# A change to a kernel

A Trainium2 kernel in raw Bass. Each change is traced through the code before it is run; then its result is given, and at the end why.

## The inputs

From the reference program:

~~~python
kernel_name = 'mk_vit_tower_d1_tok_img1024_r4_00c221'
~~~

The reference program's inputs, by name, type and shape:

~~~text
x: float32 [64, 3, 84, 84]
L0_tok_pixel_masks: float32 [4, 1, 168, 168]
L0_tok_conv_w: float32 [256, 3, 14, 14]
L0_tok_class_emb: float32 [256]
L0_tok_la_ln_q_g: float32 [256]
L0_tok_la_ln_q_b: float32 [256]
L0_tok_la_wq: float32 [256, 256]
L0_tok_la_ln_kv_g: float32 [256]
L0_tok_la_ln_kv_b: float32 [256]
L0_tok_la_wkv: float32 [256, 512]
L0_tok_la_proj_w: float32 [256, 256]
L0_tok_la_proj_b: float32 [256]
L0_tok_ga_ln_q_g: float32 [256]
L0_tok_ga_ln_q_b: float32 [256]
L0_tok_ga_wq: float32 [256, 256]
L0_tok_ga_ln_kv_g: float32 [256]
L0_tok_ga_ln_kv_b: float32 [256]
L0_tok_ga_wkv: float32 [256, 512]
L0_tok_ga_proj_w: float32 [256, 256]
L0_tok_ga_proj_b: float32 [256]
L0_tok_mod_w: float32 [256, 256]
L0_tok_mod_b: float32 [256]
L0_attn_Wq: float32 [2, 256, 256]
L0_attn_Wk: float32 [2, 256, 256]
L0_attn_Wv: float32 [2, 256, 256]
L0_attn_Wb: float32 [2, 256, 8]
L0_attn_Wo: float32 [2, 256, 256]
L0_attn_onorm_w: float32 [2, 32]
L0_attn_norm1_w: float32 [2, 256]
L0_attn_norm2_w: float32 [2, 256]
L0_attn_Wg: float32 [2, 256, 1408]
L0_attn_Wd: float32 [2, 704, 256]
L0_attn_final_norm_w: float32 [256]
L0_ffn_w_gate: float32 [704, 256]
L0_ffn_w_up: float32 [704, 256]
L0_ffn_w_down: float32 [256, 704]
~~~

## The kernel

This version passes the check below. Parts that the changes do not touch are left out, as marked.

~~~python
from contextlib import ExitStack
import concourse.bass as bass
from concourse import mybir
ALU = mybir.AluOpType
ACT = mybir.ActivationFunctionType
AX = mybir.AxisListType
F32 = mybir.dt.float32
I32 = mybir.dt.int32
P = 128
C = 256
CH = C // P
H = 8
DH = C // H
HP = P // DH
IMGS = 64
SLOTS = 5
NT = IMGS * SLOTS
NW = 4 * IMGS
NP_ = 9
HD = 5
KC, KP = 5, 120
GRP = 3 * P
LAYERS = 2
INTER = 704
FC = 6
HALVES = 2
NG = 20
PJ = 5
NB = NG // 2
EPS_LN, EPS_RMS = 1e-5, 1e-6
SCALE = C ** -0.5
(V_CLS, V_LQG, V_LQB, V_LKG, V_LKB, V_LPB, V_GQG, V_GQB, V_GKG, V_GKB, V_GPB, V_MB, V_N1, V_N2, V_FW,
 V_ON) = (0, 2, 4, 6, 8, 10, 12, 14, 16, 18, 20, 22, 24, 28, 32, 34)
NVEC = 36
T_KV, T_Q, T_PR, T_GQ, T_GKV, T_GP, T_MOD = 0, 1024, 1536, 2048, 2560, 3584, 4096
NTW = 4608
L_Q, L_K, L_VB, L_B, L_O, L_G, L_D = 0, 512, 1024, 1552, 1568, 2080, 4896
NLW = 6432
K_ID, K_BLK, K_AP, K_IC, K_LV, K_L0T = 0, 128, 256, 384, 416, 576
NK = 608
X_BANK, H_BANK = (4, 5, 0), (4, 0, 2)
LEVELS = 5
NBW = INTER // 16
ROUND_HALF = 1.5 * 2 ** 22
TIE_DOWN = 1.0 - 2.0 ** -22
def build(nc, xp, cw_d, vec_d, wt_d, wl_d, wf_d, cst_d, out):
    ctx = ExitStack()
    with ctx:
        def sb(name, shape, dt=F32):
            return ctx.enter_context(nc.sbuf_tensor(name, shape, dt))
# ... lines 51 to 89 left out
        xT = sb("xT", [P, CH, NT])
# ... lines 91 to 94 left out
        sg = cwb[:, 1280:1920].rearrange("p (j n) -> p j n", j=CH)
        rs = cwb[:, 1920:1920 + NT]
        xg = big[0:KP, :].rearrange("p (g k n) -> p g k n", g=6, k=KC)
        apm = big[:, 0:NG * P].rearrange("p (g n) -> p g n", g=NG)
# ... lines 99 to 107 left out
        oT = big[:, 10240:10880].rearrange("p (j n) -> p j n", j=CH)
# ... lines 109 to 112 left out
        bt = pf[:, 3840:4480].rearrange("p (j n) -> p j n", j=CH)
        sf = wf[:, :]
        kh = sf[:, 0:640].rearrange("p (j n) -> p j n", j=CH)
        kbq = sf[:, 640:1920].rearrange("p (a j n) -> p a j n", a=2, j=CH)
        act = sf[:, 1920:3840].rearrange("p (i n) -> p i n", i=FC)
        vf = wt[:, :]
        vs = vf[:, 0:640].rearrange("p (g n) -> p g n", g=NG)
        tb = vf[:, 640:660]
        bv = vf[:, 704:1344].rearrange("p (g n) -> p g n", g=NG)
        tc_ = vf[:, 1344:1984].rearrange("p (g n) -> p g n", g=NG)
        yc = vf[:, 1984:2624].rearrange("p (g n) -> p g n", g=NG)
        uc = vf[:, 2624:3264].rearrange("p (g n) -> p g n", g=NG)
        osb = vf[:, 3264:3904].rearrange("p (g n) -> p g n", g=NG)
        osq = vf[:, 3904:4544].rearrange("p (g n) -> p g n", g=NG)
        oss = sb("oss", [P, NG])
        h1 = sb("h1", [P, 3, C])
        xn = pf[:, 0:3 * C].rearrange("p (t n) -> p t n", t=3)
        stt = sb("stt", [P, 3, 6])
        mv = sb("mv", [P, 3, 2])
        rs3 = sb("rs3", [P, 3])
        xqT = pf[:, 3 * C:3 * C + CH * NT].rearrange("p (c n) -> p c n", c=CH)
        hh = big[:, 0:3 * INTER].rearrange("p (t n) -> p t n", t=3)
        sgu = big[:, 3 * INTER:4 * INTER]
        hqT = big[:, 3072:3072 + FC * NT].rearrange("p (i n) -> p i n", i=FC)
        qa = sb("qa", [P, 2, 48 * 16])
        qs = sb("qs", [P, 3, 48])
        ps = ctx.enter_context(nc.psum_tensor("ps", [P, 8, 512], F32))
        def bank32(b, r):
            return ps[r, b, 0:NT].rearrange("p (g n) -> p g n", n=32)
        def half(x, q, b):
            return x[32 * q:32 * q + 32, NB * b:NB * (b + 1), :].rearrange("p g n -> p (g n)")
        ident = cst[:, K_ID:K_ID + P]
        blk = cst[:, K_BLK:K_BLK + P]
# ... lines 146 to 149 left out
        def tw(at):
            return wt[:, at:at + 512].rearrange("p (c n) -> p c n", c=CH)
        def lw(at, n=C, c=CH):
            return wl[:, at:at + c * n].rearrange("p (c n) -> p c n", c=c)
        wvb = wl[:, L_VB:L_VB + 528].rearrange("p (c j n) -> p c j n", c=CH, j=2)
        wb = lw(L_B, H)
        wg = lw(L_G, 2 * INTER)
        wd = lw(L_D, C, FC)
        once = """sqsum vprod_low cw vecs consts tokw ffnw cwc wkvg ones conv copied squared xsum red_mm red mean_mm centered
            csq var_mm rstd lnq q_mm q kv_mm k_used v_kept stat_mm rk score softmax attn vprod agg aggr_t aggT
            proj_mm loc kvb_mm kvb cls_mm cls_c cls_v cls_n gq_mm u ga_mean ga_c ga_sq ga_var ga_rs ga_n ga_s ga_max
            ga_e ga_sum ga_gv ga_agg ga_proj h0 mod_mm x_mean x_c x_sq x_var x_rs wq wq_t wqT
            zeros fin_sq fin_ms fin_rs fin_y h1_t h1 stats rs3 xn xq xq_t xqT gu_mm gate hh hq hq_t hqT
            out_mm outs stored"""
        EACH = {
            "lwa": 16, "lwb": 16, "x": 4, "n_sq": 2, "n_ms": 2, "n_rs": 4, "h": 4, "k_mm": 1, "q2_mm": 1, "bt_mm": 1,
            "v_mm": 1, "silu": 10, "ss_mm": 2, "rkq": 4, "kq": 5, "wbx": 1, "ap_mm": 3, "ap": 3, "y_mm": 2 * (LEVELS - 1), "pairs": 8, "y": 2 * (LEVELS - 1),
            "z_mm": 2 * (LEVELS - 1), "tp": 2 * (LEVELS - 1), "t": 0, "u1_mm": 2, "u1": 2, "u1_two": 2, "r_mm": 2, "b2": 4, "u2_mm": 2, "u2": 2, "u2_two": 2,
            "o_mm": 2, "osq": 2, "oss": 2, "ors": 2, "on": 1, "o_t": 1, "oT": 3, "wo_mm": 2, "up_mm": FC, "sg": FC,
            "act": FC, "dn_mm": 2,
        }
        S = {n: ctx.enter_context(nc.semaphore("s_" + n)) for n in (*once.split(), *EACH)}
        s_x = [ctx.enter_context(nc.semaphore(f"s_patches{g}")) for g in range(6)]
        s_dq = ctx.enter_context(nc.semaphore("s_quant_step"))
        blk_ = ctx.enter_context(nc.Block())
        def load_layer(sp, l, what):
            if what == 0:
                sp.dma_start(wl[:, 0:L_G], wl_d[l, :, 0:L_G]).then_inc(S["lwa"], 16)
            else:
                sp.dma_start(wl[:, L_G:NLW], wl_d[l, :, L_G:NLW]).then_inc(S["lwb"], 16)
        @blk_.sync
        def _(sp):
# ... lines 182 to 193 left out
            for l in range(1, LAYERS):
                sp.wait_ge(S["wo_mm"], EACH["wo_mm"] * (l - 1) + 2)
                load_layer(sp, l, 0)
                sp.wait_ge(S["dn_mm"], EACH["dn_mm"] * (l - 1) + 2)
# ... lines 198 to 205 left out
        def _(pool):
# ... lines 207 to 209 left out
            for g in range(6):
                pool.wait_ge(s_x[g], 16)
                hf = g // 3
                for a in range(3):
# ... lines 214 to 217 left out
                    if n and not (g % 3 == 0 and a == 1):
                        pool.wait_ge(S["xsum"], n)
                    nc.gpsimd.tensor_tensor(xs[:, hf], old, new, ALU.add).then_inc(S["xsum"], 1)
                    n += 1
            for g in range(6):
# ... lines 223 to 236 left out
            pool.wait_ge(S["wq_t"], 9)
            nc.gpsimd.memset(act[0:64, FC - 1, :], 0.0).then_inc(S["zeros"], 1)
            for l in range(LAYERS):
                pool.wait_ge(S["lwa"], EACH["lwa"] * l + 16)
                if l:
                    pool.wait_ge(S["bt_mm"], l)
                nc.gpsimd.tensor_copy(wbx[:, :, :, :].rearrange("p c h d -> p (c h) d"),
                                      wb.rearrange("p c h -> p (c h)").unsqueeze(2).broadcast_to([P, CH * H, DH])
                                      ).then_inc(S["wbx"], 1)
        def rsqrt(act_, out_, in_, sem, eps, scale=1.0, k=None, layer=None):
            nc.scalar.activation(out_, in_, ACT.Ln, bias=eps, scale=scale).then_inc(S[sem], 1)
            act_.wait_ge(S[sem], k if layer is None else EACH[sem] * layer + k)
            nc.scalar.activation(out_, out_, ACT.Exp, scale=-0.5).then_inc(S[sem], 1)
        @blk_.scalar
        def _(act_):
            nc.scalar.preload_act_table_set("natural_log_exp_and_others")
            def copy_group(g):
                for c in range(CH):
                    i = 2 * g + c
                    act_.wait_ge(S["conv"], i + 1)
                    nc.scalar.copy(pecT[:, c, g * GRP:(g + 1) * GRP], ps[:, i % 4, 0:GRP]).then_inc(S["copied"], 1)
            def square_group(g):
                if g == 3:
                    act_.wait_ge(S["stat_mm"], 1)
                for c in range(CH):
                    act_.wait_ge(S["copied"], 2 * g + c + 1)
                    nc.scalar.activation(sq[:, c, g % 3 * GRP:(g % 3 + 1) * GRP], pecT[:, c, g * GRP:(g + 1) * GRP],
                                         ACT.Square).then_inc(S["squared"], 1)
            copy_group(0)
            square_group(0)
            act_.wait_ge(S["cls_c"], 1)
            nc.scalar.activation(clsv[:, 2:4], clsv[:, 0:2], ACT.Square).then_inc(S["cls_v"], 1)
            copy_group(1)
            square_group(1)
# ... lines 271 to 278 left out
            def red_sq(hf):
                if hf:
                    act_.wait_ge(S["var_mm"], hf)
                act_.wait_ge(S["centered"], hf + 1)
                nc.scalar.activation(redq[:, :, :], redc[:, :, :], ACT.Square).then_inc(S["csq"], 1)
            def red_rs(hf):
                act_.wait_ge(S["var_mm"], hf + 1)
                if hf:
                    act_.wait_ge(S["lnq"], 4 * hf)
                rsqrt(act_, rsr[:, :], ps[:, 5, 128:256], "rstd", EPS_LN, k=2 * hf + 1)
            def q_copy(hf):
                act_.wait_ge(S["q_mm"], hf + 1)
                nc.scalar.copy(q_sb[:, hf, :], ps[:, 5, 256:512]).then_inc(S["q"], 1)
            def rk_half(hf):
                act_.wait_ge(S["stat_mm"], hf + 1)
                rsqrt(act_, rk[:, hf, :], ps[:, 7 - hf, 0:NP_], "rk", EPS_LN, k=2 * hf + 1)
            def keep_v(un):
                hf, uu = divmod(un, 5)
                n = min(2, NP_ - 2 * uu)
                act_.wait_ge(S["kv_mm"], un + 1)
                nc.scalar.copy(v_sb[:, hf, 2 * uu:2 * uu + n, :],
                               ps[:, 2 + un % 2, 0:n * C].rearrange("p (n c) -> p n c", n=n)
                               ).then_inc(S["v_kept"], 1)
# ... lines 302 to 333 left out
            act_.wait_ge(S["softmax"], 3)
            nc.scalar.activation(sc[:, 0], sc[:, 0], ACT.Exp, scale=SCALE).then_inc(S["score"], 1)
            for un in range(5, 10):
                keep_v(un)
            act_.wait_ge(S["softmax"], 8)
            nc.scalar.activation(sc[:, 1], sc[:, 1], ACT.Exp, scale=SCALE).then_inc(S["score"], 1)
            act_.wait_ge(S["ga_c"], 1)
            nc.scalar.activation(lga2[:, :, :], lga[:, :, :], ACT.Square).then_inc(S["ga_sq"], 1)
            act_.wait_ge(S["ga_var"], 1)
            rsqrt(act_, rsg, ps[:, 1, 0:NW], "ga_rs", EPS_LN, k=1)
            act_.wait_ge(S["ga_max"], 2)
            nc.scalar.activation(ge[:, :, :, :], ge[:, :, :, :], ACT.Exp, scale=SCALE).then_inc(S["ga_e"], 1)
            weights_out(0, 6)
            act_.wait_ge(S["x_c"], 1)
            nc.scalar.activation(sqx[:, :, :], xT[:, :, :], ACT.Square).then_inc(S["x_sq"], 1)
            weights_out(6, 9)
            act_.wait_ge(S["x_var"], 1)
            rsqrt(act_, rs[:, :], ps[:, 1, 0:NT], "x_rs", EPS_LN, k=1)
            def norm(l, half):
                act_.wait_ge(S["x"], EACH["x"] * l + 2 + 2 * half)
                nc.scalar.activation(sqx[:, :, :], xT[:, :, :], ACT.Square).then_inc(S["n_sq"], 1)
                act_.wait_ge(S["n_ms"], EACH["n_ms"] * l + half + 1)
                rsqrt(act_, rs[:, :], ps[:, 0, 0:NT], "n_rs", EPS_RMS, k=2 * half + 1, layer=l)
            def layer(l):
# ... lines 358 to 363 left out
                for a in range(2):
                    act_.wait_ge(S["silu"], EACH["silu"] * l + a + 1)
                    nc.scalar.activation(kqsq[:, a], skq[:, a], ACT.Square).then_inc(S["silu"], 1)
                act_.wait_ge(S["bt_mm"], EACH["bt_mm"] * l + 1)
                nc.scalar.activation(bt[:, :, :], ps[:, 5:7, 0:NT], ACT.Tanh, scale=0.5).then_inc(S["silu"], 1)
                act_.wait_ge(S["v_mm"], EACH["v_mm"] * l + 1)
                for pj0, n, src in ((0, 2, ps[:, 7, 0:264]), (2, 2, ps[:, 0, 0:264]), (4, 1, ps[:, 7, 264:396])):
# ... lines 371 to 382 left out
                for lev in range(1, LEVELS):
                    for b in range(2):
                        act_.wait_ge(S["y_mm"], EACH["y_mm"] * l + 2 * (lev - 1) + b + 1)
                        if lev > 1:
                            act_.wait_ge(S["z_mm"], EACH["z_mm"] * l + 2 * (lev - 2) + b + 1)
                        nc.scalar.copy(yc[:, NB * b:NB * (b + 1), :], bank32(4 + b, slice(0, P))).then_inc(S["y"], 1)
                for b in range(2):
                    act_.wait_ge(S["u1_mm"], EACH["u1_mm"] * l + b + 1)
                    nc.scalar.copy(half(uc, 0, b), ps[0:32, 4 + b, 0:NT]).then_inc(S["u1"], 1)
                for b in range(2):
                    act_.wait_ge(S["u2_mm"], EACH["u2_mm"] * l + b + 1)
                    nc.scalar.copy(half(uc, 1, b), ps[32:64, 4 + b, 0:NT]).then_inc(S["u2"], 1)
                for b in range(2):
                    act_.wait_ge(S["o_mm"], EACH["o_mm"] * l + b + 1)
                    nc.scalar.activation(osq[:, NB * b:NB * (b + 1), :].rearrange("p g n -> p (g n)"),
                                         ps[:, 6 + b, 0:NT], ACT.Square).then_inc(S["osq"], 1)
                act_.wait_ge(S["oss"], EACH["oss"] * l + 2)
                rsqrt(act_, oss[:, :], oss[:, :], "ors", EPS_RMS, scale=1.0 / DH, k=1, layer=l)
                norm(l, 1)
                nc.scalar.preload_act_table_set("silu_and_others")
                for i in range(FC):
                    act_.wait_ge(S["up_mm"], EACH["up_mm"] * l + i + 1)
                    if i >= 2:
                        act_.wait_ge(S["act"], EACH["act"] * l + i - 1)
                    if i < FC - 1:
                        nc.scalar.activation(sg[:, i % 2, :], ps[:, i % 3, 0:NT], ACT.Silu).then_inc(S["sg"], 1)
                    else:
                        nc.scalar.activation(sg[64:P, i % 2, :], ps[0:64, i % 3, 0:NT], ACT.Silu).then_inc(S["sg"], 1)
            for l in range(LAYERS):
                layer(l)
                nc.scalar.preload_act_table_set("natural_log_exp_and_others")
            act_.wait_ge(S["x"], EACH["x"] * LAYERS + 2)
            nc.scalar.activation(sqx[:, :, :], xT[:, :, :], ACT.Square).then_inc(S["fin_sq"], 1)
            act_.wait_ge(S["fin_ms"], 1)
            rsqrt(act_, rs[:, :], ps[:, 0, 0:NT], "fin_rs", EPS_RMS, k=1)
# ... lines 418 to 424 left out
            def x_across(p):
                n = P if p < 2 else 64
                act_.wait_ge(S["xq_t"], p + 1)
                nc.scalar.copy(xqT[:, :, P * p:P * p + n],
                               ps[:, X_BANK[p], 0:2 * n].rearrange("p (c n) -> p c n", c=2)).then_inc(S["xqT"], 1)
            def gate(p):
                n = P if p < 2 else 64
                act_.wait_ge(S["gu_mm"], p + 1)
                if p:
                    act_.wait_ge(S["hh"], p)
                b = 4 * (p % 2)
                nc.scalar.activation(sgu[0:n, :].rearrange("p (a n) -> p a n", a=2), ps[0:n, b:b + 2, 0:352],
                                     ACT.Silu).then_inc(S["gate"], 1)
            def h_across(p):
                n = P if p < 2 else 64
                b = H_BANK[p]
                act_.wait_ge(S["hq_t"], p + 1)
                nc.scalar.copy(hqT[:, 0:4, P * p:P * p + n],
                               ps[:, b, 0:4 * n].rearrange("p (k n) -> p k n", k=4)).then_inc(S["hqT"], 1)
                nc.scalar.copy(hqT[:, 4, P * p:P * p + n], ps[:, b + 1, 0:n]).then_inc(S["hqT"], 1)
                nc.scalar.copy(hqT[0:64, 5, P * p:P * p + n], ps[0:64, b + 1, n:2 * n]).then_inc(S["hqT"], 1)
# ... lines 446 to 455 left out
        def _(dve):
            v = nc.vector
            steps = [0]
            def step(ins):
                steps[0] += 1
                ins.then_inc(s_dq, 1)
                dve.wait_ge(s_dq, steps[0])
            def quant_scale(src, k=0):
                p, nb = src.shape[0], src.shape[1] // 16
                am, scl, ri = (qs[0:p, 3 * k + i, 0:nb] for i in range(3))
                step(v.tensor_reduce(am, src.rearrange("p (b n) -> p b n", n=16), AX.X, ALU.max,
                                     apply_absolute_value=True))
                step(v.tensor_scalar(scl, am, 1.0 / 6.0, 1e-12, ALU.mult, ALU.max))
                step(v.reciprocal(ri, scl))
                step(v.tensor_scalar(ri, ri, TIE_DOWN, None, ALU.mult))
            def quant_step(src, k=0):
                p, nb = src.shape[0], src.shape[1] // 16
                r, m = (qa[0:p, 2 * k + i, 0:16 * nb] for i in range(2))
                step(v.tensor_tensor(r.rearrange("p (b n) -> p b n", n=16), src.rearrange("p (b n) -> p b n", n=16),
                                     qs[0:p, 3 * k + 2, 0:nb].unsqueeze(2).broadcast_to([p, nb, 16]), ALU.mult))
                step(v.tensor_scalar(m.bitcast(I32), r.bitcast(I32), 0x7F800000, None, ALU.bitwise_and))
                step(v.tensor_scalar(m, m, 1.0, ROUND_HALF, ALU.max, ALU.mult))
            def quant_round(src, done, k=0):
                p, nb = src.shape[0], src.shape[1] // 16
                r, m = (qa[0:p, 2 * k + i, 0:16 * nb] for i in range(2))
                step(v.tensor_tensor(r, r, m, ALU.add))
                step(v.tensor_tensor(r, r, m, ALU.subtract))
                v.tensor_tensor(src.rearrange("p (b n) -> p b n", n=16), r.rearrange("p (b n) -> p b n", n=16),
                                qs[0:p, 3 * k + 1, 0:nb].unsqueeze(2).broadcast_to([p, nb, 16]), ALU.mult
                                ).then_inc(S[done], 1)
                dve.wait_ge(S[done], quantized.setdefault(done, 0) + 1)
                quantized[done] += 1
            def quantize(src, done):
                quant_scale(src)
                quant_step(src)
                quant_round(src, done)
            def weights(piece, part):
                src = wf[:, piece * INTER:(piece + 1) * INTER]
                if part == 0:
                    if piece == 0:
                        dve.wait_ge(S["ffnw"], 16)
                    quant_scale(src)
                elif part == 1:
                    quant_step(src)
                else:
                    quant_round(src, "wq")
            quantized = {}
            dve.wait_ge(S["cw"], 16)
            v.tensor_reduce(cmean[:, :], cw[:, :, :], AX.X, ALU.add).then_inc(S["cwc"], 1)
            dve.wait_ge(S["cwc"], 1)
            v.tensor_scalar(cmean[:, :], cmean[:, :], 1.0 / C, None, ALU.mult).then_inc(S["cwc"], 1)
            dve.wait_ge(S["cwc"], 2)
            v.tensor_tensor(cwc[:, :, :], cw[:, :, :], cmean[:, :].unsqueeze(2).broadcast_to([KP, KC, C]),
# ... lines 509 to 522 left out
            dve.wait_ge(S["cls_n"], 2)
            v.tensor_tensor(clsv[:, 6:8], clsv[:, 6:8], vec[:, V_GQB:V_GQB + 2], ALU.add).then_inc(S["cls_n"], 1)
            for piece in range(1):
                for part in range(3):
# ... lines 527 to 533 left out
            def red_a(hf):
                cols = slice(hf * P, (hf + 1) * P)
                dve.wait_ge(S["red_mm"], hf + 1)
                v.tensor_scalar(redT[:, :, cols], ps[:, 4, 0:C].rearrange("p (c n) -> p c n", c=2), 1.0 / NP_, None,
                                ALU.mult).then_inc(S["red"], 1)
            def red_b(hf):
                cols = slice(hf * P, (hf + 1) * P)
                dve.wait_ge(S["mean_mm"], hf + 1)
                dve.wait_ge(S["red"], hf + 1)
                v.tensor_tensor(redc[:, :, :], redT[:, :, cols],
                                ps[:, 5, 0:P].unsqueeze(1).broadcast_to([P, CH, P]), ALU.subtract
                                ).then_inc(S["centered"], 1)
            def red_c(hf):
                dve.wait_ge(S["rstd"], 2 * hf + 2)
                dve.wait_ge(S["centered"], hf + 1)
                if hf:
                    dve.wait_ge(S["q_mm"], hf)
                for c in range(CH):
                    v.scalar_tensor_tensor(lnq[:, c, :], redc[:, c, :], vec[:, V_LQG + c:V_LQG + c + 1], rsr[:, :],
                                           ALU.mult, ALU.mult).then_inc(S["lnq"], 1)
                dve.wait_ge(S["lnq"], 4 * hf + 2)
                for c in range(CH):
                    v.tensor_scalar(lnq[:, c, :], lnq[:, c, :], vec[:, V_LQB + c:V_LQB + c + 1], None,
                                    ALU.add).then_inc(S["lnq"], 1)
            ku = [0]
            def k_signal(ins):
                ku[0] += 1
                ins.then_inc(S["k_used"], 1)
            def scores_bias(hf):
                dve.wait_ge(S["q"], hf + 1)
                dve.wait_ge(S["kvb"], 1)
                if ku[0]:
                    dve.wait_ge(S["k_used"], ku[0])
                else:
                    dve.wait_ge(S["u"], 3)
                k_signal(v.tensor_tensor(prod[:, 0, :], q_sb[:, hf, :], kvb[:, 0:C], ALU.mult))
                dve.wait_ge(S["k_used"], ku[0])
                k_signal(v.tensor_reduce(qkb[:, hf, :], prod[:, 0, :].rearrange("p (h d) -> p h d", h=H), AX.X,
                                         ALU.add))
            def scores(un):
                hf, uu = divmod(un, 5)
                n = min(2, NP_ - 2 * uu)
                dve.wait_ge(S["kv_mm"], un + 1)
                dve.wait_ge(S["k_used"], ku[0])
                v.tensor_tensor(prod[:, 0:n, :], ps[:, un % 2, 0:n * C].rearrange("p (n c) -> p n c", n=n),
                                q_sb[:, hf, :].unsqueeze(1).broadcast_to([P, n, C]), ALU.mult
                                ).then_inc(S["k_used"], 1)
                ku[0] += 1
                dve.wait_ge(S["k_used"], ku[0])
                k_signal(v.tensor_reduce(sc[:, hf, 2 * uu:2 * uu + n, :].rearrange("p n h -> p (n h)"),
                                         prod[:, 0:n, :].rearrange("p n (h d) -> p (n h) d", h=H), AX.X, ALU.add))
            def softmax_a(hf):
                def nh(x):
                    return x.unsqueeze(1).broadcast_to([P, NP_, H])
# ... lines 588 to 600 left out
                def nh(x):
                    return x.unsqueeze(1).broadcast_to([P, NP_, H])
# ... lines 603 to 630 left out
            def local(hf):
                dve.wait_ge(S["aggr_t"], hf + 1)
                if hf:
                    dve.wait_ge(S["proj_mm"], hf)
                v.tensor_copy(aggT[:, :, :], ps[:, 4, 0:C].rearrange("p (c n) -> p c n", c=2)).then_inc(S["aggT"], 1)
                dve.wait_ge(S["proj_mm"], hf + 1)
                cols = slice(hf * P, (hf + 1) * P)
                for c in range(CH):
                    v.scalar_tensor_tensor(locT[:, c, cols], ps[:, 5, c * P:(c + 1) * P],
                                           vec[:, V_LPB + c:V_LPB + c + 1], redT[:, c, cols], ALU.add, ALU.add
                                           ).then_inc(S["loc"], 1)
# ... lines 642 to 697 left out
            for c in range(CH):
                v.tensor_scalar(lga[:, c, :], lga[:, c, :], vec[:, V_GKB + c:V_GKB + c + 1], None,
                                ALU.add).then_inc(S["ga_n"], 1)
            gs = ps[:, 2, :].rearrange("p (j w t) -> p j w t", j=CH, w=4)
            gvp = ps[:, 3, :].rearrange("p (j w t) -> p j w t", j=CH, w=4)
            dve.wait_ge(S["ga_s"], 1)
            v.tensor_reduce(gmx[:, :, :], gs.rearrange("p j w t -> p j t w"), AX.X, ALU.max).then_inc(S["ga_max"], 1)
            dve.wait_ge(S["ga_max"], 1)
            v.tensor_tensor(ge[:, :, :, :], gs, gmx[:, :, :].unsqueeze(2).broadcast_to([P, CH, 4, IMGS]),
                            ALU.subtract).then_inc(S["ga_max"], 1)
            dve.wait_ge(S["mod_mm"], 1)
            for j in range(CH):
                v.tensor_scalar(hT0[:, j, 0:NW], ps[:, 6, j * NW:(j + 1) * NW], vec[:, V_MB + j:V_MB + j + 1], None,
                                ALU.add).then_inc(S["h0"], 1)
            dve.wait_ge(S["ga_e"], 1)
            v.tensor_reduce(gsum[:, :, :], ge[:, :, :, :].rearrange("p j w t -> p j t w"), AX.X, ALU.add
# ... lines 714 to 726 left out
            for j in range(CH):
                v.tensor_scalar(hT0[:, j, NW:NT], ps[:, 7, j * IMGS:(j + 1) * IMGS], vec[:, V_CLS + j:V_CLS + j + 1],
                                vec[:, V_GPB + j:V_GPB + j + 1], ALU.add, ALU.add).then_inc(S["h0"], 1)
            dve.wait_ge(S["x_mean"], 1)
            dve.wait_ge(S["h0"], 4)
# ... lines 732 to 735 left out
            for c in range(CH):
                v.tensor_tensor(xT[:, c, :], xT[:, c, :], rs[:, :], ALU.mult).then_inc(S["x"], 1)
            def normed(l, half, at):
                dve.wait_ge(S["n_rs"], EACH["n_rs"] * l + 2 * half + 2)
                dve.wait_ge(S["x"], EACH["x"] * l + 2 + 2 * half)
                for c in range(CH):
                    w = vec[:, at + 2 * l + c:at + 2 * l + c + 1]
                    v.scalar_tensor_tensor(hT[:, c, :], xT[:, c, :], w, rs[:, :], ALU.mult, ALU.mult
                                           ).then_inc(S["h"], 1)
            def layer(l):
                normed(l, 0, V_N1)
                dve.wait_ge(S["silu"], EACH["silu"] * l + 10)
                v.scalar_tensor_tensor(bv[:, :, :], tb.unsqueeze(2).broadcast_to([P, NG, DH]), 1.0, vs[:, :, :],
                                       ALU.add, ALU.mult).then_inc(S["kq"], 1)
                dve.wait_ge(S["rkq"], EACH["rkq"] * l + 2)
                v.tensor_tensor(kh[:, :, :], skq[:, 0], rkq[:, 0], ALU.mult).then_inc(S["kq"], 1)
# ... lines 752 to 755 left out
                v.tensor_tensor(kbq[:, 1], skq[:, 1], rkq[:, 1], ALU.mult).then_inc(S["kq"], 1)
                v.tensor_copy(ttc[:, :, :], ic.unsqueeze(1).broadcast_to([P, NG, 32])).then_inc(S["kq"], 1)
                def pairs(b):
                    g = slice(NB * b, NB * (b + 1))
                    m = cst[:, K_L0T:K_L0T + 32].bitcast(I32)
                    dve.wait_ge(S["ap"], EACH["ap"] * l + 2 + b)
                    for q in range(4):
                        r = slice(32 * q, 32 * q + 32)
                        v.copy_predicated(ttc[r, g, :], m[r, :].unsqueeze(1).broadcast_to([32, NB, 32]),
                                          apm[r, g, 32 * (q % 2):32 * (q % 2) + 32]).then_inc(S["pairs"], 1)
                    dve.wait_ge(S["pairs"], EACH["pairs"] * l + 4 * b + 4)
                    v.transpose(tc_[:, g, :].rearrange("p g n -> p (g n)"),
                                ttc[:, g, :].rearrange("p g n -> p (g n)")).then_inc(S["t"], 1)
# ... lines 769 to 779 left out
                for lev in range(1, LEVELS):
                    m = cst[:, K_LV + 32 * lev:K_LV + 32 * lev + 32].bitcast(I32)
                    for b in range(2):
                        g = slice(NB * b, NB * (b + 1))
                        dve.wait_ge(S["z_mm"], EACH["z_mm"] * l + 2 * (lev - 1) + b + 1)
                        v.copy_predicated(tc_[:, g, :], m.unsqueeze(1).broadcast_to([P, NB, 32]),
                                          bank32(6 + b, slice(0, P))).then_inc(S["tp"], 1)
                        dve.wait_ge(S["tp"], EACH["tp"] * l + 2 * (lev - 1) + b + 1)
                        v.transpose(ttc[:, g, :].rearrange("p g n -> p (g n)"),
                                    tc_[:, g, :].rearrange("p g n -> p (g n)")).then_inc(S["t"], 1)
                for b in range(2):
                    dve.wait_ge(S["u1_mm"], EACH["u1_mm"] * l + b + 1)
                    v.tensor_copy(half(uc, 2, b), ps[64:96, 4 + b, 0:NT]).then_inc(S["u1_two"], 1)
                for b in range(2):
                    dve.wait_ge(S["r_mm"], EACH["r_mm"] * l + b + 1)
                    for a in range(2):
                        q = 2 * a + 1
                        v.tensor_tensor(half(bv, q, b), half(bv, q, b), ps[32 * q:32 * q + 32, 6 + b, 0:NT], ALU.add
                                        ).then_inc(S["b2"], 1)
                for b in range(2):
                    dve.wait_ge(S["u2_mm"], EACH["u2_mm"] * l + b + 1)
                    v.tensor_copy(half(uc, 3, b), ps[96:128, 4 + b, 0:NT]).then_inc(S["u2_two"], 1)
                for b in range(2):
                    dve.wait_ge(S["osq"], EACH["osq"] * l + b + 1)
                    g = slice(NB * b, NB * (b + 1))
                    v.tensor_reduce(oss[:, g], osq[:, g, :], AX.X, ALU.add).then_inc(S["oss"], 1)
                dve.wait_ge(S["ors"], EACH["ors"] * l + 2)
                v.tensor_tensor(osb[:, :, :].rearrange("p (a g) n -> p a g n", a=2),
                                ps[:, 6:8, 0:NT].rearrange("p a (g n) -> p a g n", n=32),
                                oss[:, :].rearrange("p (a g) -> p a g", a=2).unsqueeze(3).broadcast_to([P, 2, NB, DH]),
                                ALU.mult).then_inc(S["on"], 1)
                dve.wait_ge(S["o_t"], EACH["o_t"] * l + 1)
                onw = vec[:, V_ON + l:V_ON + l + 1]
                for p in range(3):
                    src = (ps[:, 2 * 0 + 1, :].rearrange("p (s j n) -> p s j n", s=2, j=2)[:, p] if p < 2 else
                           ps[:, 2, 0:P].rearrange("p (j n) -> p j n", j=2))
                    v.tensor_scalar(oT[:, :, P * p:min(P * p + P, NT)], src, onw, None, ALU.mult
                                    ).then_inc(S["oT"], 1)
                for j in range(CH):
                    dve.wait_ge(S["wo_mm"], EACH["wo_mm"] * l + j + 1)
                    v.tensor_tensor(xT[:, j, :], xT[:, j, :], ps[:, 3 + j, 0:NT], ALU.add).then_inc(S["x"], 1)
                normed(l, 1, V_N2)
                for i in range(FC):
                    dve.wait_ge(S["sg"], EACH["sg"] * l + i + 1)
                    r = slice(0, P) if i < FC - 1 else slice(64, P)
                    b = 3 + i % 3 if i < FC - 1 else i % 3
                    v.tensor_tensor(act[r, i, :], sg[r, i % 2, :], ps[r, b, 0:NT], ALU.mult).then_inc(S["act"], 1)
                for j in range(CH):
                    dve.wait_ge(S["dn_mm"], EACH["dn_mm"] * l + j + 1)
                    v.tensor_tensor(xT[:, j, :], xT[:, j, :], ps[:, 6 + j, 0:NT], ALU.add).then_inc(S["x"], 1)
            for l in range(LAYERS):
                layer(l)
            dve.wait_ge(S["fin_rs"], 2)
# ... lines 833 to 836 left out
            dve.wait_ge(S["fin_y"], 2)
            v.tensor_tensor(hT0[:, :, :], hT0[:, :, :], xT[:, :, :], ALU.add).then_inc(S["fin_y"], 1)
            dve.wait_ge(S["h1"], 2)
            for p in range(3):
# ... lines 841 to 867 left out
        def _(pe):
            mm = nc.tensor.matmul
            def norm_sum(out_, src, weights):
                for c in range(CH):
                    last = mm(out_, weights, src[:, c], start=(c == 0), stop=(c == CH - 1))
                return last
            def conv(g):
                pe.wait_ge(s_x[g], 16)
                for c in range(CH):
                    i = 2 * g + c
                    if i >= 4:
                        pe.wait_ge(S["copied"], i - 3)
                    for k in range(KC):
                        last = mm(ps[:, i % 4, 0:GRP], cwc[:, k, c * P:(c + 1) * P], xg[:, g, k, :],
                                  start=(k == 0), stop=(k == KC - 1))
                    last.then_inc(S["conv"], 1)
            def red(hf):
                pe.wait_ge(S["xsum"], 8 * hf + 8)
                if hf:
                    pe.wait_ge(S["red"], hf)
                for c in range(CH):
                    for k in range(KC):
                        last = mm(ps[:, 4, c * P:(c + 1) * P], cw[:, k, c * P:(c + 1) * P], xs[:, hf, k, :],
                                  start=(k == 0), stop=(k == KC - 1))
                last.then_inc(S["red_mm"], 1)
            def red_mean(hf):
                pe.wait_ge(S["red"], hf + 1)
                if hf:
                    pe.wait_ge(S["q"], hf)
                norm_sum(ps[:, 5, 0:P], redT[:, :, hf * P:(hf + 1) * P], ones[:, :]).then_inc(S["mean_mm"], 1)
            def red_var(hf):
                pe.wait_ge(S["csq"], hf + 1)
                norm_sum(ps[:, 5, P:2 * P], redq[:, :, :], ones[:, :]).then_inc(S["var_mm"], 1)
            def query(hf):
                pe.wait_ge(S["lnq"], 4 * hf + 4)
                for c in range(CH):
                    last = mm(ps[:, 5, C:2 * C], lnq[:, c, :], tw(T_Q)[:, c, :], start=(c == 0), stop=(c == CH - 1))
                last.then_inc(S["q_mm"], 1)
            def stat(hf):
                pe.wait_ge(S["sqsum"], 3 * hf + 3)
                for t in range(NP_):
                    last = mm(ps[:, 7 - hf, t:t + 1], sq[:, 0, t * P:(t + 1) * P], ones[:, 0:1],
                              start=True, stop=True)
                last.then_inc(S["stat_mm"], 1)
# ... lines 912 to 924 left out
            K_AT = [2 + 2 * (un + 1) + (4 if un >= 5 else 0) for un in range(10)]
# ... lines 926 to 928 left out
            pe.wait_ge(S["vecs"], 16)
            norm_sum(ps[:, 7, 0:1], vec[:, V_CLS:V_CLS + 2].unsqueeze(2), ones[:, :]).then_inc(S["cls_mm"], 1)
            conv(1)
            pe.wait_ge(S["cls_v"], 1)
            norm_sum(ps[:, 7, 8:9], clsv[:, 2:4].unsqueeze(2), ones[:, :]).then_inc(S["cls_mm"], 1)
            pe.wait_ge(S["tokw"], 16)
            for c in range(CH):
# ... lines 936 to 969 left out
            def to_channels(hf):
                pe.wait_ge(S["agg"], 3 * hf + 3)
                if hf:
                    pe.wait_ge(S["aggT"], hf)
                else:
                    pe.wait_ge(S["red"], 2)
                for c in range(CH):
                    last = nc.tensor.transpose(ps[:, 4, c * P:(c + 1) * P], agg[:, c * P:(c + 1) * P], ident)
                last.then_inc(S["aggr_t"], 1)
            def project(hf):
                pe.wait_ge(S["aggT"], hf + 1)
                if hf:
                    pe.wait_ge(S["loc"], 2 * hf)
                else:
                    pe.wait_ge(S["q"], 2)
                for j in range(CH):
                    for c in range(CH):
                        last = mm(ps[:, 5, j * P:(j + 1) * P], tw(T_PR)[:, c, j * P:(j + 1) * P], aggT[:, c, :],
                                  start=(c == 0), stop=(c == CH - 1))
                last.then_inc(S["proj_mm"], 1)
# ... lines 990 to 1054 left out
            def norm(l, half):
                pe.wait_ge(S["n_sq"], EACH["n_sq"] * l + half + 1)
                norm_sum(ps[:, 0, 0:NT], sqx[:, :, :], ones[:, :]).then_inc(S["n_ms"], 1)
            def keep_clock(bank, n):
                for _ in range(n):
                    mm(ps[:, bank, 0:NT], ones[:, :], cst[:, 0:NT], start=True, stop=True)
            def project_to(bank, w, j):
                for c in range(CH):
                    last = mm(ps[:, bank, 0:NT], w(c, j), hT[:, c, :], start=(c == 0), stop=(c == CH - 1))
                return last
            def layer(l):
# ... lines 1066 to 1133 left out
                def solve(rows, b):
                    for g in range(NB * b, NB * (b + 1)):
                        for q in rows:
                            r = slice(32 * q, 32 * q + 32)
                            last = mm(ps[r, 4 + b, 32 * (g % NB):32 * (g % NB) + 32], ttc[r, g, :],
                                      bv[r, g, :], start=True, stop=True)
                    return last
# ... lines 1141 to 1144 left out
                for b in range(2):
                    pe.wait_ge(S["u1"], EACH["u1"] * l + b + 1)
                    pe.wait_ge(S["u1_two"], EACH["u1_two"] * l + b + 1)
                    for g in range(NB * b, NB * (b + 1)):
                        for a in range(2):
                            last = mm(ps[64 * a + 32:64 * a + 64, 6 + b, 32 * (g % NB):32 * (g % NB) + 32],
                                      apm[64 * a:64 * a + 32, g, 32:64], uc[64 * a:64 * a + 32, g, :],
                                      start=True, stop=True)
                    last.then_inc(S["r_mm"], 1)
                for b in range(2):
                    pe.wait_ge(S["b2"], EACH["b2"] * l + 2 * b + 2)
                    solve((1, 3), b).then_inc(S["u2_mm"], 1)
                for b in range(2):
                    pe.wait_ge(S["u2"], EACH["u2"] * l + b + 1)
                    pe.wait_ge(S["u2_two"], EACH["u2_two"] * l + b + 1)
                    if b == 0:
                        pe.wait_ge(S["b2"], EACH["b2"] * (l + 1))
                    for g in range(NB * b, NB * (b + 1)):
                        for a in range(2):
                            r = slice(64 * a, 64 * a + 64)
                            last = mm(ps[r, 6 + b, 32 * (g % NB):32 * (g % NB) + 32], apm[r, g, 64:P], uc[r, g, :],
                                      start=True, stop=True)
                    last.then_inc(S["o_mm"], 1)
                keep_clock(5, 5)
                pe.wait_ge(S["on"], EACH["on"] * l + 1)
                for pj in range(PJ):
                    o_ = ps[:, 1, P * pj:P * pj + P] if pj < 4 else ps[:, 2, 0:P]
                    last = nc.tensor.transpose(o_, osb[:, 4 * pj:4 * pj + 4, :].rearrange("p g n -> p (g n)"), ident)
                last.then_inc(S["o_t"], 1)
                keep_clock(5, 2)
                pe.wait_ge(S["oT"], EACH["oT"] * l + 3)
                for j in range(CH):
                    for c in range(CH):
                        last = mm(ps[:, 3 + j, 0:NT], lw(L_O)[:, c, j * P:(j + 1) * P], oT[:, c, :],
                                  start=(c == 0), stop=(c == CH - 1))
                    last.then_inc(S["wo_mm"], 1)
                keep_clock(5, 2)
                norm(l, 1)
                keep_clock(5, 4)
                pe.wait_ge(S["lwb"], 16 * l + 16)
                pe.wait_ge(S["h"], EACH["h"] * l + 4)
                pe.wait_ge(S["n_rs"], EACH["n_rs"] * l + 3)
                for i in range(FC):
                    if i >= 3:
                        pe.wait_ge(S["act"], EACH["act"] * l + i - 2)
                    if i < FC - 1:
                        project_to(i % 3, lambda c, j: wg[:, c, i * P:(i + 1) * P], 0)
                        last = project_to(3 + i % 3, lambda c, j: wg[:, c, 640 + i * P:640 + (i + 1) * P], 0)
                    else:
                        last = project_to(i % 3, lambda c, j: wg[:, c, 1280:1408], 0)
                    last.then_inc(S["up_mm"], 1)
                pe.wait_ge(S["on"], EACH["on"] * l + 1)
                pe.wait_ge(S["zeros"], 2)
                for j in range(CH):
                    for i in range(FC):
                        if j == 0:
                            pe.wait_ge(S["act"], EACH["act"] * l + i + 1)
                        last = mm(ps[:, 6 + j, 0:NT], wd[:, i, j * P:(j + 1) * P], act[:, i, :],
                                  start=(i == 0), stop=(i == FC - 1))
                    last.then_inc(S["dn_mm"], 1)
            for l in range(LAYERS):
                layer(l)
            pe.wait_ge(S["fin_sq"], 1)
            norm_sum(ps[:, 0, 0:NT], sqx[:, :, :], ones[:, :]).then_inc(S["fin_ms"], 1)
# ... lines 1209 to 1235 left out
            for p in range(3):
                n = P if p < 2 else 64
                pe.wait_ge(S["hq"], p + 1)
                pe.wait_ge(S["hh"], min(p + 2, 3))
                for k in range(FC):
                    w = min(P, INTER - k * P)
# ... lines 1242 to 1269 left out
def kernel(**inputs):
# ... lines 1271 to 1273 left out
    def a(name):
        return np.asarray(inputs[name])
    def rows(w, chunks):
        return w.reshape(chunks, P, -1).transpose(1, 0, 2).reshape(P, -1)
# ... lines 1278 to 1284 left out
    def vector(w):
        return w.reshape(CH, P).T
# ... lines 1287 to 1292 left out
    cols += [np.tile(a("L0_attn_onorm_w")[l], HP)[:, None] for l in range(LAYERS)]
# ... lines 1294 to 1310 left out
    for name, arr in arrays.items():
        arrays[name] = np.ascontiguousarray(arr)
        args.append(nc.dram_tensor(name, arr.shape, F32, kind="ExternalInput").ap())
    out = nc.dram_tensor("out", (IMGS, SLOTS, C), F32, kind="ExternalOutput").ap()
# ... lines 1315 to 1318 left out
~~~

## The check

Each version is built for the chip and then run in the instruction-level simulator with its race detector on. The run must end, and the outputs must be finite and agree with the reference within bounds. A version can fail by a data race, a semaphore race, a deadlock, NaN or inf, wrong values, a read of memory that it has not written, or a refusal by the build. The simulator fills memory that was never written with NaN and refuses most reads of bytes that still belong to an earlier tile.

## Change 1, to the kernel above

~~~diff
--- before.py
+++ after.py
@@ -122,9 +122,8 @@
         tc_ = vf[:, 1344:1984].rearrange("p (g n) -> p g n", g=NG)
         yc = vf[:, 1984:2624].rearrange("p (g n) -> p g n", g=NG)
         uc = vf[:, 2624:3264].rearrange("p (g n) -> p g n", g=NG)
-        osb = vf[:, 3264:3904].rearrange("p (g n) -> p g n", g=NG)
-        osq = vf[:, 3904:4544].rearrange("p (g n) -> p g n", g=NG)
-        oss = sb("oss", [P, NG])
+        ro = vf[:, 3264:3904].rearrange("p (j n) -> p j n", j=CH)
+        osq = vf[:, 3904:4544].rearrange("p (j n) -> p j n", j=CH)
         h1 = sb("h1", [P, 3, C])
         xn = pf[:, 0:3 * C].rearrange("p (t n) -> p t n", t=3)
         stt = sb("stt", [P, 3, 6])
@@ -165,7 +164,7 @@
             "lwa": 16, "lwb": 16, "x": 4, "n_sq": 2, "n_ms": 2, "n_rs": 4, "h": 4, "k_mm": 1, "q2_mm": 1, "bt_mm": 1,
             "v_mm": 1, "silu": 10, "ss_mm": 2, "rkq": 4, "kq": 5, "wbx": 1, "ap_mm": 3, "ap": 3, "y_mm": 2 * (LEVELS - 1), "pairs": 8, "y": 2 * (LEVELS - 1),
             "z_mm": 2 * (LEVELS - 1), "tp": 2 * (LEVELS - 1), "t": 0, "u1_mm": 2, "u1": 2, "u1_two": 2, "r_mm": 2, "b2": 4, "u2_mm": 2, "u2": 2, "u2_two": 2,
-            "o_mm": 2, "osq": 2, "oss": 2, "ors": 2, "on": 1, "o_t": 1, "oT": 3, "wo_mm": 2, "up_mm": FC, "sg": FC,
+            "o_mm": 2, "osq": 2, "oss_mm": 2, "ors": 4, "oT": 2, "wo_mm": 2, "up_mm": FC, "sg": FC,
             "act": FC, "dn_mm": 2,
         }
         S = {n: ctx.enter_context(nc.semaphore("s_" + n)) for n in (*once.split(), *EACH)}
@@ -392,12 +391,12 @@
                 for b in range(2):
                     act_.wait_ge(S["u2_mm"], EACH["u2_mm"] * l + b + 1)
                     nc.scalar.copy(half(uc, 1, b), ps[32:64, 4 + b, 0:NT]).then_inc(S["u2"], 1)
-                for b in range(2):
-                    act_.wait_ge(S["o_mm"], EACH["o_mm"] * l + b + 1)
-                    nc.scalar.activation(osq[:, NB * b:NB * (b + 1), :].rearrange("p g n -> p (g n)"),
-                                         ps[:, 6 + b, 0:NT], ACT.Square).then_inc(S["osq"], 1)
-                act_.wait_ge(S["oss"], EACH["oss"] * l + 2)
-                rsqrt(act_, oss[:, :], oss[:, :], "ors", EPS_RMS, scale=1.0 / DH, k=1, layer=l)
+                for j in range(CH):
+                    act_.wait_ge(S["o_mm"], EACH["o_mm"] * l + j + 1)
+                    nc.scalar.activation(osq[:, j, :], ps[:, 6 + j, 0:NT], ACT.Square).then_inc(S["osq"], 1)
+                for j in range(CH):
+                    act_.wait_ge(S["oss_mm"], EACH["oss_mm"] * l + j + 1)
+                    rsqrt(act_, ro[:, j, :], ps[:, 4 + j, 0:NT], "ors", EPS_RMS, scale=1.0 / DH, k=2 * j + 1, layer=l)
                 norm(l, 1)
                 nc.scalar.preload_act_table_set("silu_and_others")
                 for i in range(FC):
@@ -799,25 +798,14 @@
                 for b in range(2):
                     dve.wait_ge(S["u2_mm"], EACH["u2_mm"] * l + b + 1)
                     v.tensor_copy(half(uc, 3, b), ps[96:128, 4 + b, 0:NT]).then_inc(S["u2_two"], 1)
-                for b in range(2):
-                    dve.wait_ge(S["osq"], EACH["osq"] * l + b + 1)
-                    g = slice(NB * b, NB * (b + 1))
-                    v.tensor_reduce(oss[:, g], osq[:, g, :], AX.X, ALU.add).then_inc(S["oss"], 1)
-                dve.wait_ge(S["ors"], EACH["ors"] * l + 2)
-                v.tensor_tensor(osb[:, :, :].rearrange("p (a g) n -> p a g n", a=2),
-                                ps[:, 6:8, 0:NT].rearrange("p a (g n) -> p a g n", n=32),
-                                oss[:, :].rearrange("p (a g) -> p a g", a=2).unsqueeze(3).broadcast_to([P, 2, NB, DH]),
-                                ALU.mult).then_inc(S["on"], 1)
-                dve.wait_ge(S["o_t"], EACH["o_t"] * l + 1)
                 onw = vec[:, V_ON + l:V_ON + l + 1]
-                for p in range(3):
-                    src = (ps[:, 2 * 0 + 1, :].rearrange("p (s j n) -> p s j n", s=2, j=2)[:, p] if p < 2 else
-                           ps[:, 2, 0:P].rearrange("p (j n) -> p j n", j=2))
-                    v.tensor_scalar(oT[:, :, P * p:min(P * p + P, NT)], src, onw, None, ALU.mult
-                                    ).then_inc(S["oT"], 1)
+                for j in range(CH):
+                    dve.wait_ge(S["ors"], EACH["ors"] * l + 2 * j + 2)
+                    v.scalar_tensor_tensor(oT[:, j, :], ps[:, 6 + j, 0:NT], onw, ro[:, j, :], ALU.mult, ALU.mult
+                                           ).then_inc(S["oT"], 1)
                 for j in range(CH):
                     dve.wait_ge(S["wo_mm"], EACH["wo_mm"] * l + j + 1)
-                    v.tensor_tensor(xT[:, j, :], xT[:, j, :], ps[:, 3 + j, 0:NT], ALU.add).then_inc(S["x"], 1)
+                    v.tensor_tensor(xT[:, j, :], xT[:, j, :], ps[:, 2 + j, 0:NT], ALU.add).then_inc(S["x"], 1)
                 normed(l, 1, V_N2)
                 for i in range(FC):
                     dve.wait_ge(S["sg"], EACH["sg"] * l + i + 1)
@@ -1159,25 +1147,28 @@
                     pe.wait_ge(S["u2_two"], EACH["u2_two"] * l + b + 1)
                     if b == 0:
                         pe.wait_ge(S["b2"], EACH["b2"] * (l + 1))
-                    for g in range(NB * b, NB * (b + 1)):
-                        for a in range(2):
-                            r = slice(64 * a, 64 * a + 64)
-                            last = mm(ps[r, 6 + b, 32 * (g % NB):32 * (g % NB) + 32], apm[r, g, 64:P], uc[r, g, :],
-                                      start=True, stop=True)
-                    last.then_inc(S["o_mm"], 1)
-                keep_clock(5, 5)
-                pe.wait_ge(S["on"], EACH["on"] * l + 1)
-                for pj in range(PJ):
-                    o_ = ps[:, 1, P * pj:P * pj + P] if pj < 4 else ps[:, 2, 0:P]
-                    last = nc.tensor.transpose(o_, osb[:, 4 * pj:4 * pj + 4, :].rearrange("p g n -> p (g n)"), ident)
-                last.then_inc(S["o_t"], 1)
-                keep_clock(5, 2)
-                pe.wait_ge(S["oT"], EACH["oT"] * l + 3)
+                    for j in range(CH):
+                        for g in range(NB * b, NB * (b + 1)):
+                            pj, h = divmod(g, HP)
+                            for a in range(2):
+                                slot, head = (2 * (pj // 2) + a, pj % 2) if pj < 4 else (4, a)
+                                if head == j:
+                                    r = slice(64 * a, 64 * a + 64)
+                                    last = mm(ps[DH * h:DH * h + DH, 6 + j, IMGS * slot:IMGS * slot + IMGS],
+                                              uc[r, g, :], apm[r, g, 64:P], start=True, stop=True)
+                        if b:
+                            last.then_inc(S["o_mm"], 1)
                 for j in range(CH):
-                    for c in range(CH):
-                        last = mm(ps[:, 3 + j, 0:NT], lw(L_O)[:, c, j * P:(j + 1) * P], oT[:, c, :],
+                    pe.wait_ge(S["osq"], EACH["osq"] * l + j + 1)
+                    mm(ps[:, 4 + j, 0:NT], blk, osq[:, j, :], start=True, stop=True).then_inc(S["oss_mm"], 1)
+                keep_clock(1, 3)
+                for c in range(CH):
+                    pe.wait_ge(S["oT"], EACH["oT"] * l + c + 1)
+                    for j in range(CH):
+                        last = mm(ps[:, 2 + j, 0:NT], lw(L_O)[:, c, j * P:(j + 1) * P], oT[:, c, :],
                                   start=(c == 0), stop=(c == CH - 1))
-                    last.then_inc(S["wo_mm"], 1)
+                        if c:
+                            last.then_inc(S["wo_mm"], 1)
                 keep_clock(5, 2)
                 norm(l, 1)
                 keep_clock(5, 4)
@@ -1193,7 +1184,7 @@
                     else:
                         last = project_to(i % 3, lambda c, j: wg[:, c, 1280:1408], 0)
                     last.then_inc(S["up_mm"], 1)
-                pe.wait_ge(S["on"], EACH["on"] * l + 1)
+                pe.wait_ge(S["oT"], EACH["oT"] * l + 2)
                 pe.wait_ge(S["zeros"], 2)
                 for j in range(CH):
                     for i in range(FC):
~~~

### Trace

1. The hunks, in order.
- Views: `osb`, `oss` removed; `ro` takes vf 3264:3904, `osq` keeps 3904:4544, both now `[P, CH, NT]`.
- `EACH`: `oss`, `on`, `o_t` go; `oss_mm` 2 arrives; `ors` 2 to 4; `oT` 3 to 2.
- ScalarE: squares bank 6+j, then `rsqrt` from bank 4+j into `ro`.
- VectorE: the reduce, the scaling and three evacuations become two `scalar_tensor_tensor` from bank 6+j; the residual reads bank 2+j instead of 3+j.
- TensorE: output matmuls swap operands and write quadrant h of bank 6+j; five transposes go; `blk` sums go to bank 4+j; `keep_clock(1, 3)`; output projection into banks 2 and 3 with c outside j.
- The down projection waits on `oT` instead of `on`.

2. Is the new layout the old one? Before, `osb[:, 4*pj:4*pj+4, :]` was transposed, giving partitions 32h+d and columns 64a+img. For p<2 the evacuation sent pj = 2p+j to `oT[:, j, 128p + 64a + img]`, so slot = 2(pj//2)+a and head block = pj%2. For pj=4 the view `(j n)` made j=a and slot 4. The new line `slot, head = (2 * (pj // 2) + a, pj % 2) if pj < 4 else (4, a)` says the same. The operand swap gives uc.T @ apm, the transpose of apm.T @ uc: shape [32, 64]. These agree.

3. Are all columns written? For j=0: pj 0 fills slots 0 and 1, pj 2 fills 2 and 3, and pj 4 with a=0 fills slot 4; h runs 0..3. For j=1: pj 1, pj 3, and pj 4 with a=1. With b=0, g=0..9 covers pj 0, 1 and half of 2 (g=8, 9, h=0, 1); b=1 covers g=10..19, so g=10, 11 finish pj 2. All 320 columns in all four quadrants are filled. Every write has `start=True` and nothing accumulates, so clearing bits of the bank loses nothing.

4. Operand legality: `uc[r, g, :]` is 64 partitions by 32, `apm[r, g, 64:P]` is 64 by 64, both starting at 64a; output starts at 32h. Row position 0 or 64 and column position 0, 32, 64 or 96 are at multiples of 32.

5. Can two row tiles meet in a bank? For g=0, j=0 the two consecutive matmuls a=0 and a=1 come from rows 0-63 and 64-127, and both write partitions 0:32 of bank 6, columns 0:64 and 64:128. The old code sent a to partitions 64a, so the quadrants differed. The Trainium skill's PSUM page warns that TensorE writes from different row tiles into one bank and quadrant can raise a collision. The bytes are disjoint, there are no semaphores between them, and both are on one queue. This is a real hardware hazard, left open here; whether the check models concurrency inside TensorE is not shown.

6. `o_mm` counts: only b=1 increments, j=0 then j=1, so 2 per layer. At `2l + 1` all of bank 6's matmuls are done, since the b=0 ones were issued earlier and the TensorE page states that MATMULs complete in program order. ScalarE then reads bank 6 while TensorE writes bank 7.

7. Is the b=0 pass safe in bank 7, which it did not write before? `if b == 0: pe.wait_ge(S["b2"], EACH["b2"] * (l + 1))` requires all four VectorE adds from both banks. Closed. For inputs, b=0 touches only g 0..9, which the first half of `u1`, `u1_two`, `u2`, `u2_two` covers; b=1 waits for the second half.

8. `oss_mm` overwrites banks 4 and 5. Their last readers are the ScalarE copies `u2` and the VectorE copies `u2_two` (plus `u1`, `u1_two`). TensorE waited for both halves of each before leaving the b loop, so both banks are free. It also waits `osq` at 2l+j+1 before reading `osq[:, j, :]`. ScalarE waits `oss_mm` before reading.

9. `ors` values. Layer 0: Ln 1, wait 1, Exp 2, Ln 3, wait 3, Exp 4. Layer 1: 5..8, with waits 4+2j+1. VectorE waits 2 and 4, then 6 and 8. All increments come from ScalarE in order, so no wait can be met by a wrong one.

10. VectorE reads bank 6+j after `ors`. Is ScalarE's square of that bank finished? Ln for j waits `oss_mm`, which waited on `osq` j+1. Yes. At j=0 ScalarE may meanwhile read bank 5, not bank 6 or 7. The instruction has one PSUM tensor input and one SBUF tensor input, plus the `onw` pointer scalar, all starting at partition 0: legal. `onw` is a norm weight tiled HP times, which suits partitions (h, d).

11. Does `blk` hold ones by head? Its values are in left-out lines. The name and the `scale=1.0 / DH` suggest 32-wide blocks of ones; the printed code does not settle it.

12. Reuse of `ro`: layer 1 writes it after VectorE's layer 0 reads, since TensorE's projection waits `oT` and the chain through `wo_mm`, `x` and `norm(l, 1)` brings ScalarE behind them. Same for `osq`: ScalarE waited `oss_mm` in the earlier layer. Earlier token weights in that range of `wt` were read by TensorE or VectorE before TensorE's `o_mm`.

13. `keep_clock(1, 3)` has no wait of its own. At that point TensorE has waited both `osq` (after all earlier ScalarE copies of the layer) and `u2_two` and `b2` (the latest VectorE work), so earlier readers of bank 1 are behind it. Concurrent reads are of banks 4, 5, 6 and 7. Nothing later reads the dummy result: the next bank-1 use is `up_mm`, which starts afresh.

14. Projection: c=0 starts banks 2 and 3, c=1 accumulates into them; separate banks keep the groups apart. `wo_mm` gets 2 per layer, both at c=1, matching SP's wait and VectorE's. Later `keep_clock(5, 2)` writes bank 5: `oT` = 2 implied `ors` = 4, so Ln's read of bank 5 is done. `up_mm` reaches banks 2 and 3 after `h` = 4l+4, which follows the residual adds on VectorE.

15. Removed waits: `on` protected banks 6 and 7 before the down projection; `S["oT"]` at 2l+2 now follows VectorE's reads of both. `oss`, `o_t` and `on` have no remaining printed user.

16. Weighing: layout, counts and cross-engine bank handoffs close. The riskiest new access is the pair of adjacent row tiles in one quadrant of bank 6+j; its bytes are disjoint and its issue order is fixed, but hardware concurrency leaves a possible bank conflict, the runner-up forecast being B. The riskiest cross-engine reuse, both banks in the b=0 pass, is closed by the full `b2` wait. A pass is forecast with moderate confidence.

Verdict before the run: it passes the check (chance of passing: 64 in 100).

### Result

The version failed with a data race.

~~~text
PsumBankConflict: PSUM bank conflict (core 0): PE WRITE(ps) and the earlier PE WRITE(ps) both use PSUM bank 6, partitions 0-31, and nothing orders them: the earlier instruction is PE instruction #1096 and engine PE is only synchronized with PE instructions through #1075. PSUM collision: two Tensor Engine matmuls from different row tiles (stationary operands at SBUF partitions 0 and 64, tiling mode 64x32) write the same PSUM bank quadrant (partitions 0-31 and 0-31) without ordering. The PE array runs different row tiles of one tiling mode concurrently; on trn2 this is NRT error 1004 (PSUM_COLLISION) at 4 or more fp32 columns per matmul and silently wrong sums at 1-2 columns.
Prior Instruction I-1976 :  PE Matmult wait:S[s_b2]>=4 out=[dt.float32@ps_set+3072:[[4096, 32], [1, 64]]] in=[dt.float32@big_set+64:[[11520, 64], [1, 64]], dt.float32@wt_set+2624:[[4608, 64], [1, 32]]] start_tensor_calc=True stop_tensor_calc=True tile_size=(64, 32) tile_position=(0, 0) 
Current Instruction I-1977 :  PE Matmult out=[dt.float32@ps_set+3136:[[4096, 32], [1, 64]]] in=[dt.float32@big_set+737344:[[11520, 64], [1, 64]], dt.float32@wt_set+297536:[[4608, 64], [1, 32]]] start_tensor_calc=True stop_tensor_calc=True tile_size=(64, 32) tile_position=(64, 0) 
~~~

## Trying a fix

Step 5 found this hazard: I-1976 and I-1977 are its a=0 and a=1 matmuls, tile positions (0, 0) and (64, 0), in bank 6, partitions 0-31. #1096 is the earlier one, and PE is synchronized only through #1075. The repair tried here orders row-tile switches by completion.

~~~diff
--- before.py
+++ after.py
@@ -165,5 +165,5 @@
             "v_mm": 1, "silu": 10, "ss_mm": 2, "rkq": 4, "kq": 5, "wbx": 1, "ap_mm": 3, "ap": 3, "y_mm": 2 * (LEVELS - 1), "pairs": 8, "y": 2 * (LEVELS - 1),
             "z_mm": 2 * (LEVELS - 1), "tp": 2 * (LEVELS - 1), "t": 0, "u1_mm": 2, "u1": 2, "u1_two": 2, "r_mm": 2, "b2": 4, "u2_mm": 2, "u2": 2, "u2_two": 2,
-            "o_mm": 2, "osq": 2, "oss_mm": 2, "ors": 4, "oT": 2, "wo_mm": 2, "up_mm": FC, "sg": FC,
+            "o_row": 2, "o_mm": 2, "osq": 2, "oss_mm": 2, "ors": 4, "oT": 2, "wo_mm": 2, "up_mm": FC, "sg": FC,
             "act": FC, "dn_mm": 2,
         }
@@ -1148,15 +1148,19 @@
                     if b == 0:
                         pe.wait_ge(S["b2"], EACH["b2"] * (l + 1))
-                    for j in range(CH):
-                        for g in range(NB * b, NB * (b + 1)):
-                            pj, h = divmod(g, HP)
-                            for a in range(2):
+                    for k, a in enumerate((b, 1 - b)):
+                        if k:
+                            pe.wait_ge(S["o_row"], EACH["o_row"] * l + b + 1)
+                        r = slice(64 * a, 64 * a + 64)
+                        for j in range(CH):
+                            for g in range(NB * b, NB * (b + 1)):
+                                pj, h = divmod(g, HP)
                                 slot, head = (2 * (pj // 2) + a, pj % 2) if pj < 4 else (4, a)
                                 if head == j:
-                                    r = slice(64 * a, 64 * a + 64)
                                     last = mm(ps[DH * h:DH * h + DH, 6 + j, IMGS * slot:IMGS * slot + IMGS],
                                               uc[r, g, :], apm[r, g, 64:P], start=True, stop=True)
-                        if b:
-                            last.then_inc(S["o_mm"], 1)
+                            if b and k:
+                                last.then_inc(S["o_mm"], 1)
+                        if k == 0:
+                            last.then_inc(S["o_row"], 1)
                 for j in range(CH):
                     pe.wait_ge(S["osq"], EACH["osq"] * l + j + 1)
~~~

The row tiles now run in the order 0, 1 for b=0 and 1, 0 for b=1. Each switch waits for the last matmul before it through `o_row`, and the step from b=0 to b=1 stays on one row tile. `o_row` rises twice a layer and `o_mm` still twice, each after all writes of its bank. The remaining risk is a fault the first message hid, most likely an unprinted reader of bank 1, 2 or 3, or the values of `blk`. Chance of passing: 80 in 100.

The patched version passed the check.

The run confirms that two `o_row` waits a layer order the row tiles in banks 6 and 7; the patched version was not run on a chip. The patch cures the fault and keeps the new layout. It gives up overlap between the a=0 and a=1 matmuls, including pairs in different banks that needed no order. The printed `solve` and `r_mm` matmuls keep their row tiles in separate quadrants, so nothing there needs mending.

## Why change 1 failed

The deciding rule is on the Trainium skill's PSUM page and in the message: different row tiles of one tiling mode may not write one bank and quadrant at once, and software must order them. Disjoint columns do not help. Before the change, `ps[r, 6 + b, ...]` kept a=0 in partitions 0-63 and a=1 in partitions 64-127, so no two row tiles shared a quadrant.

A chip is harmed: the skill page records error 1004 at 4 or more fp32 columns per matmul, and these have 64.

The trace in hindsight. Step 5 found the exact pair and the right rule, then left it: "whether the check models concurrency inside TensorE is not shown". The stated check includes a race detector, the rule says software must order such writes, and the two printed matmuls have no semaphore between them. That was enough to forecast a failure, yet step 16 ranked it below a pass. "its issue order is fixed" in step 16 gave weight to queue order, which does not keep row tiles apart: the Trainium skill's TensorE page has packed matmuls starting about 4 ns apart.

Step 5's contrast with the old code was right.

Step 6 used in-order completion correctly for the `o_mm` count; that does not prevent overlap in time. The patched version uses the same property to let one increment on the last matmul stand for a whole row tile's group, and adds the wait that turns it into an order.

To carry over. When a change swaps matmul operands or moves outputs, list for all matmuls that no completion wait separates the start partition of the stationary operand and the output's bank and quadrant; two different row tiles of one tiling mode on one bank and quadrant need an order by completion between them, whatever their columns.
